# A change to a kernel

A Trainium2 kernel in raw Bass. Each change is traced through the code before it is run; then its result is given, and at the end why.

## The inputs

From the reference program:

~~~python
kernel_name = 'mk_early_fusion_d1_tok_img768_r4_9bf861'
~~~

The reference program's inputs, by name, type and shape:

~~~text
x: float32 [64, 3, 224, 224]
txt: float32 [64, 128, 192]
L0_tok_ln_w: float32 [768]
L0_tok_ln_b: float32 [768]
L0_tok_W: float32 [768, 192]
L0_tok_b: float32 [192]
L0_tok_pos_emd: float32 [1, 196, 192]
L0_attn_A_log: float32 [192, 16]
L0_attn_W_bc: float32 [32, 192]
L0_attn_b_bc: float32 [32]
L0_attn_W_1: float32 [1, 192]
L0_attn_b_1: float32 [1]
L0_attn_W_d: float32 [192, 1]
L0_attn_b_d: float32 [192]
L0_ffn_Wg: float32 [128, 192]
L0_ffn_e_bias: float32 [128]
L0_ffn_W_gate_up: float32 [128, 192, 928]
L0_ffn_W_down: float32 [128, 464, 192]
L0_ffn_Wsg: float32 [192, 928]
L0_ffn_Wsu: float32 [192, 928]
L0_ffn_Wsd: float32 [928, 192]
~~~

## The kernel

This version passes the check below. Parts that the changes do not touch are left out, as marked.

~~~python
from contextlib import ExitStack
import concourse.bass as bass
from concourse import mybir
F32 = mybir.dt.float32
BF16 = mybir.dt.bfloat16
U32 = mybir.dt.uint32
ALU = mybir.AluOpType
ACT = mybir.ActivationFunctionType
AX = mybir.AxisListType
B, L, D, N = 64, 324, 192, 16
IMG, TXT = 196, 128
PATCH, PC = 768, 6
ROWS = (98, 98, 128)
OFF = (0, 98, 196)
PAIRS = B // 2
T_ALL = B * L
LO, HI = 128, D - 128
E, CAP, TOPK = 128, 192, 6
HID, HC = 464, 116
NF = HID // HC
SHID = 928
NJ = SHID // HC
HALF = CAP // 2
SCALE = 2.5
EPS = 1e-5
BIG = 3.0e38
XW = D + 2
class Turn:
    def __init__(self, v, p, h):
        self.v, self.p, self.h = v, p, h
    @classmethod
    def fixed(cls, n):
        return cls(n, n % 2, n // 2)
    def plus(self, k):
        return Turn(self.v + k, (self.p + k) % 2, self.h + (self.p + k) // 2)
# ... lines 36 to 92 stand in the diff
    with ExitStack() as outer:
        ident = outer.enter_context(nc.sbuf_tensor("ident", [128, 128], F32))
# ... lines 95 to 99 left out
class Buffers:
    def __init__(self, nc, ctx, ident, block_end):
        sb = lambda name, shape, dt=F32: ctx.enter_context(nc.sbuf_tensor(name, shape, dt))
        self.ident, self.block_end = ident, block_end
        self.ident_bf = sb("ident_bf", [128, 128], BF16)
        self.ones = sb("ones", [128, 128])
        self.zeros = sb("zeros", [128, 2 * L])
        self.w_tok = sb("w_tok", [128, PC, D + 2])
        self.pos = sb("pos", [ROWS[0], 2, D])
        self.a_neg = sb("a_neg", [128, 2, N])
        self.wbc = sb("wbc", [128, 3, 64])
        self.bc_bias = sb("bc_bias", [32, 2])
        self.w1 = sb("w1", [128, 6, 128])
# ... lines 113 to 118 stand in the diff
        self.ws_u = sb("ws_u", [128, 3, SHID])
        self.ws_d = sb("ws_d", [HC, NJ, D])
        two = lambda name, shape, dt=F32, n=2: [sb(f"{name}{p}", shape, dt) for p in range(n)]
        self.x_in = sb("x_in", [128, 2, PC, IMG])
        self.x_sq = sb("x_sq", [128, PC, IMG])
        self.emb = sb("emb", [ROWS[0], 2, 2, 196])
        self.h = two("h", [128, 2, 3, D])
        self.h2 = two("h2_", [128, 2, 3, D])
# ... lines 127 to 129 left out
        self.ln_sq = sb("ln_sq", [128, 2, 3, D])
        self.xf = sb("xf", [128, 3, L])
        self.x2f = two("x2f", [128, 3, L])
# ... lines 133 to 139 stand in the diff
        self.b_wide = two("b_wide", [128, 3, L])
        self.state = two("state", [128, 3, L], n=4)
        self.y = two("y", [128, 3, L])
        self.th = sb("th", [HC, 2, L])
        self.ag = sb("ag", [HC, 2, L])
        self.inter = sb("inter", [HC, NJ, 2, L])
        self.gt = sb("gt", [128, 6, E])
# ... lines 147 to 150 left out
        self.cnt = sb("cnt", [E, 2 * L])
        self.run = sb("run", [E, 1])
        self.ps = ctx.enter_context(nc.psum_tensor("ps", [128, 8, 512], F32))
def prepare(nc, ctx, a, out, dram_x, b):
    sem = lambda name: ctx.enter_context(nc.semaphore(name))
    filled, made, loaded, prepared = sem("filled"), sem("made"), sem("loaded"), sem("prepared")
    mean_full, bias_full, a_exp, padded = sem("mean_full"), sem("bias_full"), sem("a_exp"), sem("padded")
    with ExitStack() as tmp:
        sb = lambda name, shape, dt=F32: tmp.enter_context(nc.sbuf_tensor(name, shape, dt))
# ... lines 160 to 175 left out
        for half in range(2):
# ... lines 177 to 190 left out
        with nc.Block() as block:
# ... lines 192 to 214 left out
            def _(dve):
                done = [0]
                def step(ins):
                    done[0] += 1
                    ins.then_inc(prepared, 1)
                    dve.wait_ge(prepared, done[0])
# ... lines 221 to 234 left out
                dve.wait_ge(bias_full, 1)
# ... lines 236 to 241 stand in the diff
                step(nc.vector.tensor_scalar(b.ws_d[:], b.ws_d[:], 0.5, None, ALU.mult))
# ... lines 243 to 247 left out
            def _(act):
# ... lines 249 to 251 left out
            def _(pe):
                pe.wait_ge(prepared, 3 + PC)
                for c in range(PC):
                    mm = nc.tensor.matmul(b.ps[:, 0, 0:D], mean_w, b.w_tok[:, c, 0:D], start=(c == 0), stop=(c == PC - 1))
                mm.then_inc(mean_full, 1)
                pe.wait_ge(prepared, 3 + 2 * PC)
                for c in range(PC):
                    wide = b.xf[:].rearrange("p a b -> p (a b)")[:, 128 * c:128 * c + ROWS[0]]
                    mm = nc.tensor.matmul(b.ps[0:ROWS[0], 1, 0:D], wide, w_raw[:, c, :], start=(c == 0), stop=(c == PC - 1))
                mm.then_inc(bias_full, 1)
def phase1(nc, ctx, a, out, dram_x, dram_cnt, ident, block_end):
    b = Buffers(nc, ctx, ident, block_end)
# ... lines 264 to 275 stand in the diff
    ln_var = [sem(f"ln{k}_var") for k in (1, 2)]
# ... lines 277 to 279 left out
    parts_ready = sem("parts_ready")
    soft_abs, soft_exp, soft_ready, du_ready = sem("soft_abs"), sem("soft_exp"), sem("soft_ready"), sem("du_ready")
    decay_ready, scan_done = sem("decay_ready"), sem("scan_done")
    b_full, b_copied, input_ready = sem("b_full"), sem("b_copied"), sem("input_ready")
    c_full, c_used, y_added = sem("c_full"), sem("c_used"), sem("y_added")
    resid_done = sem("resid_done")
    mask_ready, factor_ready, cnt_ready = sem("mask_ready"), sem("factor_ready"), sem("cnt_ready")
    g_full, th_ready, g_used = sem("g_full"), sem("th_ready"), sem("g_used")
    u_full, inter_ready, out_ready = sem("u_full"), sem("inter_ready"), sem("out_ready")
    out_stored = [sem(f"out_stored{p}") for p in range(2)]
    rows_stored, cnt_stored = sem("rows_stored"), sem("cnt_stored")
    waited = sem("waited")
    LINKS = {"emb": 7, "ln1": 7, "ln2": 7, "bc": 4, "soft": 1, "choose": 5, "weigh": 4}
    chains = {k: sem(f"chain_{k}") for k in LINKS}
    class Chain:
        def __init__(self, eng, name, t, start=0):
            self.eng, self.sem, self.base, self.n = eng, chains[name], LINKS[name] * t.v, start
        def __call__(self, ins, alone=False):
# ... lines 298 to 300 left out
            if alone:
                self.eng.sem_inc(waited, 1)
    def token_rows(dram, t, k):
        return dram[bass.ds(t.v * (2 * L), 2 * L)].rearrange("(b r) d -> r b d", b=2)[OFF[k]:OFF[k] + ROWS[k]]
# ... lines 305 to 311 stand in the diff
                        wait(sp, emb_var, t.v)
                        sp.dma_start(b.x_in[:], a["x"][bass.ds(t.v * 2, 2)].rearrange("b p c t -> p b c t")).then_inc(x_loaded, 16)
                    elif kind == "load_txt":
                        wait(sp, resid_done, t.v - 1)
                        sp.dma_start(b.h[t.p][:, :, 2, :], a["txt"][bass.ds(t.v * 2, 2)].rearrange("b r d -> r b d")).then_inc(txt_loaded[t.p], 16)
                    elif kind == "store_out":
                        sp.wait_ge(out_ready, t.v + 1)
                        for c in range(3):
                            sp.dma_start(token_rows(out, t, c), b.h2[t.p][0:ROWS[c], :, c, :]).then_inc(out_stored[t.p], 16)
                    elif kind == "store_mid":
                        sp.wait_ge(factor_ready, t.v + 1)
                        for c in range(3):
                            sp.dma_start(token_rows(dram_x, t, c), b.x2[0:ROWS[c], :, c, :]).then_inc(rows_stored, 16)
# ... lines 325 to 338 stand in the diff
                        if n == 0:
                            pool.wait_ge(du_ready, t.v + 1)
                        pool.wait_ge(b_copied, N * t.v + n + 1)
                        wait(pool, y_added, 15 * t.v + (max(n - 4, 1) if n >= 4 else n - 3))
                        nc.gpsimd.tensor_tensor(b.state[n % 4][:], b.du[t.p][:], b.b_wide[n % 2][:], ALU.mult).then_inc(input_ready, 1)
                    elif kind == "fill_c" and n > 0:
                        pool.wait_ge(c_used, N * t.v + n + 1)
                        y = b.y[t.p][:]
                        if n == 1:
                            wait(pool, resid_done, t.v - 1)
                            nc.gpsimd.tensor_tensor(y, b.state[0][:], b.state[1][:], ALU.add).then_inc(y_added, 1)
# ... lines 350 to 356 stand in the diff
                act.wait_ge(var_sem, t.v + 1)
# ... lines 358 to 368 stand in the diff
                        wait(act, scan_done, N * t.v + k - 1)
                        to = b.decay[k % 2]
                        nc.scalar.activation(to[:, 0:2, 1:L], b.delta[t.p][:, 0:2, 1:L], ACT.Exp, scale=b.a_neg[:, 0, k:k + 1])
                        nc.scalar.activation(to[:, 2, 1:L], b.delta[t.p][:, 2, 1:L], ACT.Exp, scale=b.a_neg[:, 1, k:k + 1]).then_inc(decay_ready, 1)
# ... lines 373 to 387 stand in the diff
                        m = int(kind[2]) - 1
                        act.wait_ge(ln_centered[m], t.v + 1)
# ... lines 390 to 441 stand in the diff
                s = stat[0:rows, m, :, 0:cols]
                link(nc.vector.tensor_tensor(s[:, 0, :], s[:, 5, :], s[:, 5, :], ALU.mult))
# ... lines 444 to 454 stand in the diff
                        s = b.state[k % 4][:].rearrange("p a t -> p (a t)")
                        nc.vector.tensor_tensor_scan(s, b.decay[k % 2][:].rearrange("p a t -> p (a t)"), s, 0.0,
                                                     ALU.mult, ALU.add).then_inc(scan_done, 1)
# ... lines 458 to 486 stand in the diff
                        link(nc.vector.tensor_scalar(s[:, 0, :], col(D), 1.0 / PATCH, None, ALU.mult))
# ... lines 488 to 490 left out
                    elif kind == "emb_scale":
# ... lines 492 to 495 left out
                        to = b.h[t.p][0:ROWS[0], :, 0:2, :]
# ... lines 497 to 523 left out
                    elif kind in ("ln1_scale", "ln2_scale"):
# ... lines 525 to 530 left out
                        if m == 0:
                            nc.vector.tensor_tensor(x[:, :, :, 0:LO], x[:, :, :, 0:LO], r.unsqueeze(3).broadcast_to([128, 2, 3, LO]), ALU.mult).then_inc(ln_done[m], 1)
# ... lines 533 to 541 stand in the diff
                        link(nc.vector.tensor_copy(b.mid_part[:], v))
                        nc.vector.tensor_copy(p[32:64], b.mid_part[:])
                        link(nc.vector.tensor_tensor(v, v, b.mid_part[:], ALU.subtract))
# ... lines 545 to 557 stand in the diff
                        link(nc.vector.tensor_tensor(b.ch[:], b.gt[:], b.e_bias[:].unsqueeze(1).broadcast_to([128, 6, E]), ALU.add), alone=True)
                        for c in range(6):
                            ins = nc.vector.max(b.top8[:, c, :], b.ch[:, c, :])
                        link(ins)
                        link(nc.vector.memset(b.top8[:, :, TOPK:8], -BIG), alone=True)
                        for c in range(6):
                            ins = nc.vector.match_replace(b.ch[:, c, :], b.top8[:, c, :], b.ch[:, c, :], BIG)
                        link(ins)
                        nc.vector.tensor_scalar(b.mask[:], b.ch[:], BIG / 2, None, ALU.is_ge).then_inc(mask_ready, 1)
                    elif kind == "weigh":
# ... lines 568 to 572 left out
                        link(nc.vector.tensor_scalar(den, den, 1e-20, None, ALU.add))
# ... lines 574 to 641 stand in the diff
                        x = (b.xn, b.x2)[m]
# ... lines 643 to 701 stand in the diff
    for i in range(E_FIRST, E_FROM):
# ... lines 703 to 709 left out
def phase2(nc, ctx, a, out, dram_x, dram_cnt, ident, block_end):
    sb = lambda name, shape, dt=F32: ctx.enter_context(nc.sbuf_tensor(name, shape, dt))
    sem = lambda name: ctx.enter_context(nc.semaphore(name))
    KC = D // 2
# ... lines 714 to 720 left out
    row = sb("row", [HALF, 2, E])
# ... lines 722 to 733 left out
    th = sb("e_th", [HC, 2, 2 * CAP])
    ag = sb("e_ag", [HC, 2, 2 * CAP])
    inter = sb("e_inter", [HC, 2, 2 * CAP])
    yo = two("yo", [HALF, 2, D])
    ps = ctx.enter_context(nc.psum_tensor("e_ps", [128, 8, 512], F32))
    g_ps, u_ps = ps[0:HC, 0:2, 0:2 * CAP], ps[0:HC, 2:4, 0:2 * CAP]
# ... lines 740 to 749 left out
            def step(ins):
                n[0] += 1
                ins.then_inc(found, 1)
                dve.wait_ge(found, n[0])
# ... lines 754 to 786 left out
            def body(i, todo):
                for kind, lag in todo:
                    t = i.plus(-lag)
                    if kind == "load_up":
                        wait(sp, e_u_full, t.v - 1)
                        sp.dma_start(w_up[t.p][:], a["we_up"][bass.ds(t.v, 1)].rearrange("o p c f -> p (o c) f")).then_inc(up_loaded[t.p], 16)
                    elif kind == "load_down":
                        wait(sp, down_full, t.v - 1)
                        sp.dma_start(w_down[t.p][:], a["we_down"][bass.ds(t.v, 1)].rearrange("o p c f -> p (o c) f")).then_inc(down_loaded[t.p], 16)
# ... lines 796 to 826 left out
            def body(i, todo):
                for kind, lag in todo:
                    t = i.plus(-lag)
                    if kind == "turn":
                        act.wait_ge(turn_full, t.v + 1)
                        wait(act, e_u_full, t.v - 1)
                        nc.scalar.activation(xgt[t.p][:].rearrange("p c s -> p (c s)"), ps[0:KC, 5, 0:2 * CAP], ACT.Copy).then_inc(xgt_ready, 1)
                        act.wait_ge(gate_full, t.v + 1)
                        wait(act, weight_ready, t.v)
                        nc.scalar.activation(tw[:], ps[0:HALF, 6, 0:2], ACT.Tanh, scale=0.5).then_inc(tw_ready, 1)
                    elif kind == "up_g":
                        act.wait_ge(e_g_full, t.v + 1)
                        wait(act, e_g_used, t.v)
                        nc.scalar.activation(th[:], g_ps, ACT.Tanh, scale=0.5).then_inc(e_th_ready, 1)
# ... lines 841 to 967 left out
~~~

## The check

Each version is built for the chip and then run in the instruction-level simulator with its race detector on. The run must end, and the outputs must be finite and agree with the reference within bounds. A version can fail by a data race, a semaphore race, a deadlock, NaN or inf, wrong values, a read of memory that it has not written, or a refusal by the build. The simulator fills memory that was never written with NaN and refuses most reads of bytes that still belong to an earlier tile.

## Change 1, to the kernel above

~~~diff
--- before.py
+++ after.py
@@ -36,57 +36,83 @@
 def wait(eng, sem, value):
     if not (isinstance(value, int) and value <= 0):
         eng.wait_ge(sem, value)
-def schedule():
-    ups = [[] for _ in range(N)]
-    for e in range(2 * NJ):
-        ups[4 + e * 12 // (2 * NJ)].append(("up_g" if e % 2 == 0 else "up_u", 2, e // 2))
-    slot_a = {
-        0: [("down", 3, 0)], 1: [("down", 3, 1)], 2: [("down", 3, 2), ("store_out", 3, 0)],
-        3: [("resid", 1, 0)], 4: [("resid", 1, 1)], 5: [("resid", 1, 2), ("load_txt", -1, 0), ("ln2_center", 1, 0)],
-        6: [("ln2_var", 1, 0)], 7: [("ln2_scale", 1, 0)],
-        8: [("x2_turn", 1, 0)], 9: [("x2_turn", 1, 1)], 10: [("x2_turn", 1, 2)],
-        11: [("gate", 1, 0), ("gate", 1, 1)], 12: [("choose", 1, 0)], 13: [("weigh", 1, 0)],
-        14: [("count", 1, 0)], 15: [("store_mid", 1, 0)],
-    }
-    slot_b = {
-        2: [("emb", -1, 0)], 3: [("emb", -1, 1)], 4: [("emb_stats", -1, 0), ("load_x", -2, 0)], 5: [("emb_scale", -1, 0)],
-        6: [("ln1_center", -1, 0)], 7: [("ln1_var", -1, 0)], 8: [("ln1_scale", -1, 0)],
-        9: [("x1_turn", -1, 0)], 10: [("x1_turn", -1, 1)], 11: [("x1_turn", -1, 2)],
-        12: [("bc_values", -1, 0), ("step_size", -1, 0)], 13: [("step_size", -1, 1), ("step_size", -1, 2)],
-        14: [("softplus", -1, 0)],
-    }
-    out = []
+def schedule(engine):
+    at = []
+    def put(piece, lag, k, **steps):
+        if engine in steps:
+            at.append((steps[engine], len(at), (piece, lag, k)))
     for n in range(N):
-        if n + 1 < N:
-            out.append(("decay", 0, n + 1))
-        out.append(("scan", 0, n))
-        if n + 2 < N:
-            out.append(("fill_b", 0, n + 2))
-        out += slot_a.get(n, [])
-        out.append(("fill_c", 0, n))
-        out += slot_b.get(n, []) + ups[n]
-    return out + [("decay", -1, 0), ("fill_b", -1, 0), ("fill_b", -1, 1)]
-SCHEDULE = schedule()
-MISC = {"down", "resid", "x2_turn", "gate", "count", "emb", "x1_turn", "bc_values", "step_size"}
+        b, lag = 2 * (n - 2) + 1, 0
+        if b < 0:
+            b, lag = b + 32, -1
+        put("fill_b", lag, n, pe=b, act=b + 1, pool=b + 2)
+        d, lag = (2 * n - 1.5, 0) if n else (30.5, -1)
+        put("decay", lag, n, act=d)
+        put("scan", 0, n, dve=2 * n)
+        put("fill_c", 0, n, pe=2 * n, dve=2 * n + 1, pool=2 * n + 2)
+    for k in range(3):
+        put("down_a", 3, k, pe=2 * k + 0.1)
+        put("down", 3, k, pe=2 * k + 1.1, dve=2 * k + 2.1)
+        put("resid", 1, k, pe=4.2 + k, dve=5.2 + k)
+        put("x2_turn", 1, k, pe=14.2 + k, act=15.2 + k)
+        put("x1_turn", -1, k, pe=17.2 + k, act=18.2 + k)
+        put("step_size", -1, k, pe=23.2 + k, act=24.2 + k)
+    put("store_out", 3, 0, sp=7)
+    put("load_x", -2, 0, sp=1)
+    put("load_txt", -1, 0, sp=8.4)
+    put("ln2_center", 1, 0, dve=8.3, act=9.3)
+    put("ln2_var", 1, 0, dve=10.3, act=11.3)
+    put("ln2_scale", 1, 0, dve=12.3)
+    put("emb_scale", -1, 0, dve=9.4)
+    put("ln1_center", -1, 0, dve=11.4, act=12.4)
+    put("ln1_var", -1, 0, dve=13.4, act=14.4)
+    put("ln1_scale", -1, 0, dve=15.4)
+    for k in range(2):
+        put("gate", 1, k, pe=20.3 + k, act=21.3 + k)
+        put("emb_a", -2, k, pe=8.5 + 6 * k, act=7.5 + 5.2 * k)
+        put("emb", -2, k, pe=11.5 + 6 * k, act=12.6 + 6 * k)
+    put("bc_values", -1, 0, pe=22.3, act=23.3, dve=24.3)
+    put("softplus", -1, 0, act=27.3, dve=28.3)
+    put("choose", 1, 0, dve=22.4)
+    put("weigh", 1, 0, dve=25.4)
+    put("count", 1, 0, pe=26.4, dve=27.4)
+    put("store_mid", 1, 0, sp=28.4)
+    put("emb_stats", -2, 0, dve=20.4, act=21.4)
+    for k in range(NJ):
+        for n, piece in enumerate(("up_g", "up_u")):
+            step = 6.6 + 1.6 * (2 * k + n)
+            put(piece, 2, k, pe=step, act=step + 0.9, dve=step + 1)
+    return [piece for _, _, piece in sorted(at)]
+SCHEDULE = {engine: schedule(engine) for engine in ("pe", "act", "dve", "pool", "sp")}
+WORK, SUMS = 0, 1
+BANK = {"resid": WORK, "x2_turn": WORK, "gate": WORK, "count": WORK, "x1_turn": WORK, "bc_values": WORK, "step_size": WORK,
+        "down": SUMS, "emb": SUMS}
 FIRST_BODY, LOOP_FROM, LOOP_TO, LAST_BODY = -2, 3, 29, PAIRS + 2
-def pieces(i):
-    return [x for x in SCHEDULE if 0 <= i - x[1] < PAIRS]
-def shared_bank_uses(i):
-    return sum(k in MISC for k, _, _ in pieces(i))
-def run_bodies(eng, body):
-    uses = 0
+def pieces(engine, i):
+    return [x for x in SCHEDULE[engine] if 0 <= i - x[1] < PAIRS]
+def bank_uses(i):
+    return [sum(BANK.get(kind) == bank for kind, _, _ in pieces("pe", i)) for bank in (WORK, SUMS)]
+def use_number(i, before):
+    def use(piece, k):
+        same = [x for x in pieces("pe", i) if BANK.get(x[0]) == BANK[piece]]
+        return before[BANK[piece]] + [(kind, n) for kind, _, n in same].index((piece, k)) + 1
+    return use
+def run_bodies(eng, engine, body):
+    before = [0, 0]
+    add = lambda n, times: [b + x * times for b, x in zip(before, n)]
     for i in range(FIRST_BODY, LOOP_FROM):
-        body(Turn.fixed(i), pieces(i), uses)
-        uses += shared_bank_uses(i)
-    steady = shared_bank_uses(LOOP_FROM)
+        body(Turn.fixed(i), pieces(engine, i), use_number(i, before))
+        before = add(bank_uses(i), 1)
+    steady = bank_uses(LOOP_FROM)
     with eng.Fori(0, (LOOP_TO - LOOP_FROM) // 2) as r:
         for q in range(2):
             start = Turn.fixed(LOOP_FROM + q)
-            body(Turn(start.v + 2 * r, start.p, start.h + r), pieces(LOOP_FROM), uses + q * steady + 2 * steady * r)
-    uses += steady * (LOOP_TO - LOOP_FROM)
+            so_far = [x + 2 * n * r for x, n in zip(add(steady, q), steady)]
+            body(Turn(start.v + 2 * r, start.p, start.h + r), pieces(engine, LOOP_FROM), use_number(LOOP_FROM, so_far))
+    before = add(steady, LOOP_TO - LOOP_FROM)
     for i in range(LOOP_TO, LAST_BODY + 1):
-        body(Turn.fixed(i), pieces(i), uses)
-        uses += shared_bank_uses(i)
+        body(Turn.fixed(i), pieces(engine, i), use_number(i, before))
+        before = add(bank_uses(i), 1)
 def build(nc, a, out):
     dram_x = nc.dram_tensor("token_rows", (T_ALL + CAP, XW), F32).ap()
     dram_cnt = nc.dram_tensor("running_counts", (E * B, L), F32).ap()
@@ -113,6 +139,7 @@
         self.wd = sb("wd", [128, 2])
         self.bd = sb("bd", [128, 2])
         self.pick = sb("pick", [96, 32], BF16)
+        self.pick2 = sb("pick2", [96, N, 128], BF16)
         self.wg = sb("wg", [128, 3, E])
         self.e_bias = sb("e_bias", [128, E])
         self.ws_g = sb("ws_g", [128, 3, SHID])
@@ -133,7 +160,7 @@
         self.delta = two("delta", [128, 3, L])
         self.du = two("du", [128, 3, L])
         self.soft = sb("soft", [128, 3, L])
-        self.bcv = sb("bcv", [32, 2, L])
+        self.bcv = self.ln_sq[0:32].rearrange("p b k d -> p (b k d)")[:, 0:2 * L].rearrange("p (c t) -> p c t", c=2)
         self.mid_part = sb("mid_part", [32, 2, L], BF16)
         self.parts = two("parts", [96, 2, L], BF16)
         self.decay = two("decay", [128, 3, L])
@@ -236,6 +263,10 @@
                 for k in range(2):
                     step(nc.vector.tensor_tensor(b.pos[:, k, :], b.pos[:, k, :], b.ps[0:ROWS[0], 1, 0:D], ALU.add))
                     step(nc.vector.tensor_tensor(b.pos[:, k, :], b.pos[:, k, :], b_tok, ALU.add))
+                dve.wait_ge(made, 5)
+                for half in range(2):
+                    step(nc.vector.tensor_copy(b.pick2[:, :, HI * half:HI * half + HI],
+                                               b.pick[:, N * half:N * half + N].unsqueeze(2).broadcast_to([96, N, HI])))
                 dve.wait_ge(a_exp, 1)
                 step(nc.vector.tensor_scalar(b.a_neg[:], b.a_neg[:], -1.0, None, ALU.mult))
                 step(nc.vector.scalar_tensor_tensor(b.bd[:], b.wd[:], b1, b.bd[:], ALU.mult, ALU.add))
@@ -264,12 +295,14 @@
     prepare(nc, ctx, a, out, dram_x, b)
     sem = lambda name: ctx.enter_context(nc.semaphore(name))
     ps, stat = b.ps, b.stat
-    wide = ps[:, 0:3, 0:L]
-    g_ps, u_ps = ps[0:HC, 3:5, 0:L], ps[0:HC, 5:7, 0:L]
-    misc = ps[:, 7, :]
+    flat = ps[:].rearrange("p b c -> p (b c)")
+    b_bank, c_bank = 0, 2 * 512
+    gu_ps = ps[0:HC, 4:6, 0:L]
+    work, sums = ps[:, 6, :], ps[:, 7, :]
     x_loaded, sq_ready, sq_used = sem("x_loaded"), sem("sq_ready"), sem("sq_used")
     txt_loaded = [sem(f"txt_loaded{p}") for p in range(2)]
-    misc_full, misc_free = sem("misc_full"), sem("misc_free")
+    work_full, work_free = sem("work_full"), sem("work_free")
+    sums_full, sums_free = sem("sums_full"), sem("sums_free")
     emb_var, emb_log, emb_r0, emb_done = sem("emb_var"), sem("emb_log"), sem("emb_r0"), sem("emb_done")
     ln_centered = [sem(f"ln{k}_centered") for k in (1, 2)]
     ln_squared = [sem(f"ln{k}_squared") for k in (1, 2)]
@@ -305,7 +338,7 @@
     with nc.Block() as block:
         @block.sync
         def _(sp):
-            def body(i, todo, uses):
+            def body(i, todo, use):
                 for kind, lag, k in todo:
                     t = i.plus(-lag)
                     if kind == "load_x":
@@ -325,14 +358,14 @@
                         sp.wait_ge(cnt_ready, t.v + 1)
                         sp.dma_start(dram_cnt.rearrange("(e b) l -> e b l", e=E)[:, bass.ds(t.v * 2, 2), :],
                                      b.cnt[:].rearrange("e (b l) -> e b l", b=2)).then_inc(cnt_stored, 16)
-            run_bodies(sp, body)
+            run_bodies(sp, "sp", body)
             for p in range(2):
                 sp.wait_ge(out_stored[p], 48 * PAIRS // 2)
             sp.wait_ge(rows_stored, 48 * PAIRS)
             sp.wait_ge(cnt_stored, 16 * PAIRS)
         @block.gpsimd
         def _(pool):
-            def body(i, todo, uses):
+            def body(i, todo, use):
                 for kind, lag, n in todo:
                     t = i.plus(-lag)
                     if kind == "fill_b":
@@ -350,7 +383,7 @@
                         else:
                             pool.wait_ge(y_added, 15 * t.v + n - 1)
                             nc.gpsimd.tensor_tensor(y, y, b.state[n % 4][:], ALU.add).then_inc(y_added, 1)
-            run_bodies(pool, body)
+            run_bodies(pool, "pool", body)
         @block.scalar
         def _(act):
             def rsqrt_guess(m, rows, cols, var_sem, log_sem, out_sem, t):
@@ -358,11 +391,9 @@
                 nc.scalar.activation(stat[0:rows, m, 5, 0:cols], stat[0:rows, m, 4, 0:cols], ACT.Ln).then_inc(log_sem, 1)
                 act.wait_ge(log_sem, t.v + 1)
                 nc.scalar.activation(stat[0:rows, m, 5, 0:cols], stat[0:rows, m, 5, 0:cols], ACT.Exp, scale=-0.5).then_inc(out_sem, 1)
-            def body(i, todo, uses):
+            def body(i, todo, use):
                 for kind, lag, k in todo:
                     t = i.plus(-lag)
-                    if kind in MISC:
-                        uses = uses + 1
                     if kind == "decay":
                         if k == 0:
                             act.wait_ge(du_ready, t.v + 1)
@@ -373,15 +404,16 @@
                     elif kind == "fill_b":
                         act.wait_ge(b_full, N * t.v + k + 1)
                         wait(act, input_ready, N * t.v + k - 1)
-                        nc.scalar.activation(b.b_wide[k % 2][:], wide, ACT.Copy).then_inc(b_copied, 1)
-                    elif kind == "emb":
+                        nc.scalar.activation(b.b_wide[k % 2][:].rearrange("p a t -> p (a t)"), flat[:, b_bank:b_bank + 3 * L], ACT.Copy).then_inc(b_copied, 1)
+                    elif kind == "emb_a":
                         act.wait_ge(x_loaded, 16 * t.v + 16)
                         wait(act, sq_used, 2 * t.v + k)
                         nc.scalar.activation(b.x_sq[:], b.x_in[:, k], ACT.Square).then_inc(sq_ready, 1)
-                        act.wait_ge(misc_full, uses)
+                    elif kind == "emb":
+                        act.wait_ge(sums_full, use(kind, k))
                         if k == 0:
                             wait(act, emb_done, t.v)
-                        nc.scalar.activation(b.emb[:, k].rearrange("p a b -> p (a b)"), misc[0:ROWS[0], 0:392], ACT.Copy).then_inc(misc_free, 1)
+                        nc.scalar.activation(b.emb[:, k].rearrange("p a b -> p (a b)"), sums[0:ROWS[0], 0:392], ACT.Copy).then_inc(sums_free, 1)
                     elif kind == "emb_stats":
                         rsqrt_guess(0, ROWS[0], 4, emb_var, emb_log, emb_r0, t)
                     elif kind in ("ln1_center", "ln2_center"):
@@ -390,52 +422,52 @@
                         if m == 0:
                             wait(act, ln_var[1], t.v - 1)
                         else:
-                            wait(act, ln_var[0], min(t.v + 2, PAIRS) if isinstance(t.v, int) else t.v + 2)
+                            wait(act, parts_ready, min(t.v + 2, PAIRS) if isinstance(t.v, int) else t.v + 2)
                         centered = b.xn[:] if m == 0 else b.x2[:, :, :, 0:D]
                         nc.scalar.activation(b.ln_sq[:], centered, ACT.Square).then_inc(ln_squared[m], 1)
                     elif kind in ("ln1_var", "ln2_var"):
                         m = int(kind[2]) - 1
                         rsqrt_guess(m + 1, 128, 6, ln_var[m], ln_log[m], ln_r0[m], t)
                     elif kind == "x1_turn":
-                        act.wait_ge(misc_full, uses)
+                        act.wait_ge(work_full, use(kind, k))
                         if k == 0:
                             wait(act, du_ready, t.v)
-                        nc.scalar.activation(b.xf[:, k, :], misc[:, 0:L], ACT.Copy).then_inc(misc_free, 1)
+                        nc.scalar.activation(b.xf[:, k, :], work[:, 0:L], ACT.Copy).then_inc(work_free, 1)
                     elif kind == "x2_turn":
-                        act.wait_ge(misc_full, uses)
+                        act.wait_ge(work_full, use(kind, k))
                         if k == 0:
                             wait(act, u_full, NJ * (t.v - 1))
-                        nc.scalar.activation(b.x2f[t.p][:, k, :], misc[:, 0:L], ACT.Copy).then_inc(misc_free, 1)
+                        nc.scalar.activation(b.x2f[t.p][:, k, :], work[:, 0:L], ACT.Copy).then_inc(work_free, 1)
                     elif kind == "bc_values":
-                        act.wait_ge(misc_full, uses)
+                        act.wait_ge(work_full, use(kind, k))
                         wait(act, parts_ready, t.v)
-                        nc.scalar.activation(b.bcv[:, 0, :], misc[0:32, 0:L], ACT.Identity, bias=b.bc_bias[:, 0:1])
-                        nc.scalar.activation(b.bcv[:, 1, :], misc[32:64, 0:L], ACT.Identity, bias=b.bc_bias[:, 1:2]).then_inc(misc_free, 1)
+                        nc.scalar.activation(b.bcv[:, 0, :], work[0:32, 0:L], ACT.Identity, bias=b.bc_bias[:, 0:1])
+                        nc.scalar.activation(b.bcv[:, 1, :], work[32:64, 0:L], ACT.Identity, bias=b.bc_bias[:, 1:2]).then_inc(work_free, 1)
                     elif kind == "step_size":
                         col = 1 if k == 2 else 0
-                        act.wait_ge(misc_full, uses)
+                        act.wait_ge(work_full, use(kind, k))
                         if k == 0:
                             wait(act, du_ready, t.v)
                             wait(act, decay_ready, N * (t.v - 1))
                         scale, bias = b.wd[:, col:col + 1], b.bd[:, col:col + 1]
-                        nc.scalar.activation(b.soft[:, k, :], misc[:, 0:L], ACT.Abs, scale=scale, bias=bias).then_inc(soft_abs, 1)
-                        nc.scalar.activation(b.delta[t.p][:, k, :], misc[:, 0:L], ACT.Relu, scale=scale, bias=bias).then_inc(misc_free, 1)
+                        nc.scalar.activation(b.soft[:, k, :], work[:, 0:L], ACT.Abs, scale=scale, bias=bias).then_inc(soft_abs, 1)
+                        nc.scalar.activation(b.delta[t.p][:, k, :], work[:, 0:L], ACT.Relu, scale=scale, bias=bias).then_inc(work_free, 1)
                     elif kind == "softplus":
                         act.wait_ge(soft_abs, 3 * t.v + 3)
                         nc.scalar.activation(b.soft[:], b.soft[:], ACT.Exp, scale=-1.0).then_inc(soft_exp, 1)
                         act.wait_ge(soft_exp, t.v + 1)
                         nc.scalar.activation(b.soft[:], b.soft[:], ACT.Ln, bias=1.0).then_inc(soft_ready, 1)
                     elif kind == "gate":
-                        act.wait_ge(misc_full, uses)
+                        act.wait_ge(work_full, use(kind, k))
                         if k == 0:
                             wait(act, factor_ready, t.v)
-                        nc.scalar.activation(b.gt[0:98, 3 * k:3 * k + 2, :], misc[0:98, 0:256].rearrange("p (k e) -> p k e", k=2), ACT.Tanh, scale=0.5)
-                        nc.scalar.activation(b.gt[:, 3 * k + 2, :], misc[:, 256:384], ACT.Tanh, scale=0.5).then_inc(misc_free, 1)
+                        nc.scalar.activation(b.gt[0:98, 3 * k:3 * k + 2, :], work[0:98, 0:256].rearrange("p (k e) -> p k e", k=2), ACT.Tanh, scale=0.5)
+                        nc.scalar.activation(b.gt[:, 3 * k + 2, :], work[:, 256:384], ACT.Tanh, scale=0.5).then_inc(work_free, 1)
                     elif kind == "up_g":
                         act.wait_ge(g_full, NJ * t.v + k + 1)
                         wait(act, g_used, NJ * t.v + k)
-                        nc.scalar.activation(b.th[:], g_ps, ACT.Tanh, scale=0.5).then_inc(th_ready, 1)
-            run_bodies(act, body)
+                        nc.scalar.activation(b.th[:], gu_ps, ACT.Tanh, scale=0.5).then_inc(th_ready, 1)
+            run_bodies(act, "act", body)
         @block.vector
         def _(dve):
             def newton(m, rows, cols, link):
@@ -444,11 +476,9 @@
                 link(nc.vector.scalar_tensor_tensor(s[:, 1, :], s[:, 0, :], -0.5, s[:, 4, :], ALU.mult, ALU.mult))
                 link(nc.vector.scalar_tensor_tensor(s[:, 3, :], s[:, 1, :], 1.5, s[:, 5, :], ALU.add, ALU.mult))
                 return s[:, 3, :]
-            def body(i, todo, uses):
+            def body(i, todo, use):
                 for kind, lag, k in todo:
                     t = i.plus(-lag)
-                    if kind in MISC:
-                        uses = uses + 1
                     if kind == "scan":
                         dve.wait_ge(decay_ready, N * t.v + k + 1)
                         dve.wait_ge(input_ready, N * t.v + k + 1)
@@ -458,29 +488,30 @@
                     elif kind == "fill_c":
                         dve.wait_ge(c_full, N * t.v + k + 1)
                         dve.wait_ge(scan_done, N * t.v + k + 1)
-                        nc.vector.tensor_tensor(b.state[k % 4][:], b.state[k % 4][:], wide, ALU.mult).then_inc(c_used, 1)
+                        s = b.state[k % 4][:].rearrange("p a t -> p (a t)")
+                        nc.vector.tensor_tensor(s, s, flat[:, c_bank:c_bank + 3 * L], ALU.mult).then_inc(c_used, 1)
                     elif kind == "down":
-                        dve.wait_ge(misc_full, uses)
+                        dve.wait_ge(sums_full, use(kind, k))
                         r, to = ROWS[k], b.h2[t.p]
-                        ins = nc.vector.tensor_tensor(to[0:r, :, k, :], to[0:r, :, k, :], misc[0:r, 0:2 * D].rearrange("p (b d) -> p b d", b=2), ALU.add)
-                        ins.then_inc(misc_free, 1)
+                        ins = nc.vector.tensor_tensor(to[0:r, :, k, :], to[0:r, :, k, :], sums[0:r, 0:2 * D].rearrange("p (b d) -> p b d", b=2), ALU.add)
+                        ins.then_inc(sums_free, 1)
                         if k == 2:
-                            dve.wait_ge(misc_free, uses)
+                            dve.wait_ge(sums_free, use(kind, k))
                             nc.vector.memset(stat[0:1, 0, 2, 4:5], 0.0).then_inc(out_ready, 1)
                     elif kind == "resid":
-                        dve.wait_ge(misc_full, uses)
+                        dve.wait_ge(work_full, use(kind, k))
                         if k == 0:
                             wait(dve, out_stored[t.p], 48 * t.h)
                         r = ROWS[k]
                         nc.vector.tensor_tensor(b.h2[t.p][0:r, :, k, 0:LO], b.h[t.p][0:r, :, k, 0:LO],
-                                                misc[0:r, 0:2 * LO].rearrange("p (b d) -> p b d", b=2), ALU.add)
+                                                work[0:r, 0:2 * LO].rearrange("p (b d) -> p b d", b=2), ALU.add)
                         nc.vector.tensor_tensor(b.h2[t.p][0:r, :, k, LO:D], b.h[t.p][0:r, :, k, LO:D],
-                                                misc[0:r, 2 * LO:2 * LO + 2 * HI].rearrange("p (b d) -> p b d", b=2), ALU.add).then_inc(misc_free, 1)
+                                                work[0:r, 2 * LO:2 * LO + 2 * HI].rearrange("p (b d) -> p b d", b=2), ALU.add).then_inc(work_free, 1)
                         if k == 2:
-                            dve.wait_ge(misc_free, uses)
+                            dve.wait_ge(work_free, use(kind, k))
                             nc.vector.memset(stat[0:1, 0, 2, 5:6], 0.0).then_inc(resid_done, 1)
                     elif kind == "emb_stats":
-                        dve.wait_ge(misc_free, uses)
+                        dve.wait_ge(sums_free, use("emb", 1))
                         link = Chain(dve, "emb", t)
                         col = lambda c: b.emb[:, :, :, c:c + 1].rearrange("p b k c -> p (b k) c")[:, :, 0]
                         s = stat[0:ROWS[0], 0, :, 0:4]
@@ -533,9 +564,9 @@
                         else:
                             nc.vector.tensor_tensor(x[:, :, :, 0:D], x[:, :, :, 0:D], r.unsqueeze(3).broadcast_to([128, 2, 3, D]), ALU.mult).then_inc(ln_done[m], 1)
                     elif kind == "bc_values":
-                        dve.wait_ge(misc_free, uses)
+                        dve.wait_ge(work_free, use(kind, k))
                         wait(dve, c_full, N * (t.v - 1))
-                        p, v = b.parts[t.p], b.bcv[:]
+                        p, v = b.parts[t.p], b.bcv
                         link = Chain(dve, "bc", t)
                         link(nc.vector.tensor_copy(p[0:32], v))
                         link(nc.vector.tensor_tensor(v, v, p[0:32], ALU.subtract))
@@ -545,13 +576,13 @@
                         nc.vector.tensor_copy(p[64:96], v).then_inc(parts_ready, 1)
                     elif kind == "softplus":
                         dve.wait_ge(soft_ready, t.v + 1)
-                        dve.wait_ge(misc_free, uses)
+                        dve.wait_ge(work_free, use("step_size", 2))
                         wait(dve, input_ready, N * (t.v - 1))
                         link = Chain(dve, "soft", t)
                         link(nc.vector.tensor_tensor(b.delta[t.p][:], b.delta[t.p][:], b.soft[:], ALU.add))
                         nc.vector.tensor_tensor(b.du[t.p][:], b.delta[t.p][:], b.xf[:], ALU.mult).then_inc(du_ready, 1)
                     elif kind == "choose":
-                        dve.wait_ge(misc_free, uses)
+                        dve.wait_ge(work_free, use("gate", 1))
                         wait(dve, cnt_ready, t.v)
                         link = Chain(dve, "choose", t)
                         link(nc.vector.tensor_scalar(b.gt[:], b.gt[:], 0.5, 0.5, ALU.mult, ALU.add))
@@ -574,68 +605,65 @@
                         link(nc.vector.reciprocal(b.top8[:, :, 1], den))
                         nc.vector.tensor_scalar(b.x2[:, :, :, D], b.top8[:, :, 1].rearrange("p (b k) -> p b k", b=2), SCALE / 4, None, ALU.mult).then_inc(factor_ready, 1)
                     elif kind == "count":
-                        dve.wait_ge(misc_full, uses)
+                        dve.wait_ge(work_full, use(kind, k))
                         wait(dve, cnt_ready, t.v)
                         wait(dve, cnt_stored, 16 * t.v)
-                        nc.vector.tensor_tensor_scan(b.cnt[:], misc.bitcast(BF16)[:, 0:2 * L], b.zeros[:], b.run[:, 0:1], ALU.add, ALU.add).then_inc(misc_free, 1)
-                        dve.wait_ge(misc_free, uses)
+                        nc.vector.tensor_tensor_scan(b.cnt[:], work.bitcast(BF16)[:, 0:2 * L], b.zeros[:], b.run[:, 0:1], ALU.add, ALU.add).then_inc(work_free, 1)
+                        dve.wait_ge(work_free, use(kind, k))
                         nc.vector.tensor_copy(b.run[:], b.cnt[:, 2 * L - 1:2 * L])
                         nc.vector.tensor_copy(b.block_end[:, bass.ds(t.v * 2, 2)], b.cnt[:, L - 1:2 * L:L]).then_inc(cnt_ready, 1)
                     elif kind == "up_g":
                         dve.wait_ge(th_ready, NJ * t.v + k + 1)
                         wait(dve, inter_ready, NJ * t.v + k)
-                        nc.vector.scalar_tensor_tensor(b.ag[:], b.th[:], 1.0, g_ps, ALU.add, ALU.mult).then_inc(g_used, 1)
+                        nc.vector.scalar_tensor_tensor(b.ag[:], b.th[:], 1.0, gu_ps, ALU.add, ALU.mult).then_inc(g_used, 1)
                     elif kind == "up_u":
                         dve.wait_ge(u_full, NJ * t.v + k + 1)
                         dve.wait_ge(g_used, NJ * t.v + k + 1)
                         if k == 0:
                             wait(dve, out_ready, t.v)
-                        nc.vector.tensor_tensor(b.inter[:, k], b.ag[:], u_ps, ALU.mult).then_inc(inter_ready, 1)
-            run_bodies(dve, body)
+                        nc.vector.tensor_tensor(b.inter[:, k], b.ag[:], gu_ps, ALU.mult).then_inc(inter_ready, 1)
+            run_bodies(dve, "dve", body)
         @block.tensor
         def _(pe):
             def both(to, weights, tiles, batch, cols):
                 nc.tensor.matmul(to, weights[:, 0, cols], tiles[:, batch, :], start=True, stop=False)
                 return nc.tensor.matmul(to, weights[:, 1 + batch, cols], tiles[:, 2, :], start=False, stop=True)
-            def spread(t, n, c):
-                rhs = b.parts[t.p][:, c, :]
-                for q in range(2):
-                    nc.tensor.matmul(ps[:, q, 0:L], b.pick[:, 16 * q + n:16 * q + n + 1].broadcast_to([96, 128]), rhs, start=True, stop=True)
-                for q in range(2):
-                    mm = nc.tensor.matmul(ps[HI * q:HI * q + HI, 2, 0:L], b.pick[:, 16 * q + n:16 * q + n + 1].broadcast_to([96, HI]), rhs, start=True, stop=True)
-                return mm
-            def body(i, todo, uses):
+            def spread(t, n, c, bank):
+                rhs, edge = b.parts[t.p][:, c, :], 512 - L
+                row = lambda q: b.pick[:, 16 * q + n:16 * q + n + 1].broadcast_to([96, 128])
+                to = lambda first, last: flat[:, bank + first:bank + last]
+                nc.tensor.matmul(to(0, L), row(0), rhs, start=True, stop=True)
+                nc.tensor.matmul(to(L, 512), row(1), rhs[:, 0:edge], start=True, stop=True)
+                nc.tensor.matmul(to(512, 2 * L), row(1), rhs[:, edge:L], start=True, stop=True)
+                return nc.tensor.matmul(to(2 * L, 3 * L), b.pick2[:, n, :], rhs, start=True, stop=True)
+            def body(i, todo, use):
                 for kind, lag, k in todo:
                     t = i.plus(-lag)
-                    if kind in MISC:
-                        wait(pe, misc_free, uses)
-                        uses = uses + 1
+                    if BANK.get(kind) == WORK:
+                        wait(pe, work_free, use(kind, k) - 1)
+                    elif kind in ("down_a", "emb_a"):
+                        wait(pe, sums_free, use(kind[:-2], k) - 1)
                     if kind == "fill_b":
                         if k == 0:
                             pe.wait_ge(parts_ready, t.v + 1)
-                        if k in (1, 2):
-                            pe.wait_ge(b_copied, N * t.v + k)
-                        else:
-                            wait(pe, c_used, N * t.v + (k - 2 if k else 0))
-                        spread(t, k, 0).then_inc(b_full, 1)
+                        wait(pe, b_copied, N * t.v + k)
+                        spread(t, k, 0, b_bank).then_inc(b_full, 1)
                     elif kind == "fill_c":
-                        if k + 2 < N:
-                            pe.wait_ge(b_copied, N * t.v + k + 3)
-                        else:
-                            pe.wait_ge(c_used, N * t.v + k)
-                        spread(t, k, 1).then_inc(c_full, 1)
-                    elif kind == "down":
+                        wait(pe, c_used, N * t.v + k)
+                        spread(t, k, 1, c_bank).then_inc(c_full, 1)
+                    elif kind in ("down_a", "down"):
                         pe.wait_ge(inter_ready, NJ * (t.v + 1))
-                        for q in range(2):
-                            for j in range(NJ):
-                                mm = nc.tensor.matmul(misc[0:ROWS[k], D * q:D * q + D], b.inter[:, j, q, OFF[k]:OFF[k] + ROWS[k]], b.ws_d[:, j, :],
-                                                      start=(j == 0), stop=(j == NJ - 1))
-                        mm.then_inc(misc_full, 1)
+                        q = 0 if kind == "down_a" else 1
+                        for j in range(NJ):
+                            mm = nc.tensor.matmul(sums[0:ROWS[k], D * q:D * q + D], b.inter[:, j, q, OFF[k]:OFF[k] + ROWS[k]], b.ws_d[:, j, :],
+                                                  start=(j == 0), stop=(j == NJ - 1))
+                        if q == 1:
+                            mm.then_inc(sums_full, 1)
                     elif kind == "resid":
                         pe.wait_ge(y_added, 15 * (t.v + 1))
                         for q in range(3):
-                            mm = nc.tensor.transpose(misc[0:ROWS[k], 128 * q:128 * q + 128], b.y[t.p][:, q, OFF[k]:OFF[k] + ROWS[k]], b.ident[:])
-                        mm.then_inc(misc_full, 1)
+                            mm = nc.tensor.transpose(work[0:ROWS[k], 128 * q:128 * q + 128], b.y[t.p][:, q, OFF[k]:OFF[k] + ROWS[k]], b.ident[:])
+                        mm.then_inc(work_full, 1)
                     elif kind in ("x1_turn", "x2_turn"):
                         m = int(kind[1]) - 1
                         pe.wait_ge(ln_done[m], t.v + 1)
@@ -643,59 +671,60 @@
                         for c in range(3):
                             r = ROWS[c]
                             source = x[0:r, k, c, 0:LO] if k < 2 else b.xm[m][0:r, c].rearrange("p b d -> p (b d)")
-                            mm = nc.tensor.transpose(misc[:, OFF[c]:OFF[c] + r], source, b.ident[0:r, 0:r])
-                        mm.then_inc(misc_full, 1)
+                            mm = nc.tensor.transpose(work[:, OFF[c]:OFF[c] + r], source, b.ident[0:r, 0:r])
+                        mm.then_inc(work_full, 1)
                     elif kind == "gate":
                         for c in range(3):
-                            to, at = misc[0:ROWS[c], E * c:E * c + E], slice(OFF[c], OFF[c] + ROWS[c])
+                            to, at = work[0:ROWS[c], E * c:E * c + E], slice(OFF[c], OFF[c] + ROWS[c])
                             nc.tensor.matmul(to, b.x2f[t.p][:, k, at], b.wg[:, 0, :], start=True, stop=False)
                             mm = nc.tensor.matmul(to, b.x2f[t.p][:, 2, at], b.wg[:, 1 + k, :], start=False, stop=True)
-                        mm.then_inc(misc_full, 1)
+                        mm.then_inc(work_full, 1)
                     elif kind == "count":
                         pe.wait_ge(mask_ready, t.v + 1)
-                        turned = misc.bitcast(BF16)
+                        turned = work.bitcast(BF16)
                         for q in range(2):
                             for c in range(3):
                                 r = ROWS[c]
                                 mm = nc.tensor.transpose(turned[:, L * q + OFF[c]:L * q + OFF[c] + r], b.mask[0:r, 3 * q + c, :], b.ident_bf[0:r, 0:r])
-                        mm.then_inc(misc_full, 1)
-                    elif kind == "emb":
+                        mm.then_inc(work_full, 1)
+                    elif kind in ("emb_a", "emb"):
                         pe.wait_ge(sq_ready, 2 * t.v + k + 1)
-                        for c in range(2):
-                            at = slice(98 * c, 98 * c + 98)
-                            for f in range(PC):
-                                mm = nc.tensor.matmul(misc[0:98, 196 * c + D + 2:196 * c + D + 4], b.x_sq[:, f, at], b.ones[:, 0:2], start=(f == 0), stop=(f == PC - 1))
-                            if c == 1:
-                                mm.then_inc(sq_used, 1)
-                            for f in range(PC):
-                                mm = nc.tensor.matmul(misc[0:98, 196 * c:196 * c + D + 2], b.x_in[:, k, f, at], b.w_tok[:, f, :], start=(f == 0), stop=(f == PC - 1))
-                        mm.then_inc(misc_full, 1)
+                        c = 0 if kind == "emb_a" else 1
+                        at = slice(98 * c, 98 * c + 98)
+                        for f in range(PC):
+                            mm = nc.tensor.matmul(sums[0:98, 196 * c + D + 2:196 * c + D + 4], b.x_sq[:, f, at], b.ones[:, 0:2], start=(f == 0), stop=(f == PC - 1))
+                        if c == 1:
+                            mm.then_inc(sq_used, 1)
+                        for f in range(PC):
+                            mm = nc.tensor.matmul(sums[0:98, 196 * c:196 * c + D + 2], b.x_in[:, k, f, at], b.w_tok[:, f, :], start=(f == 0), stop=(f == PC - 1))
+                        if c == 1:
+                            mm.then_inc(sums_full, 1)
                     elif kind == "bc_values":
                         for q in range(3):
-                            mm = nc.tensor.matmul(misc[0:64, 0:L], b.wbc[:, q, :], b.xf[:, q, :], start=(q == 0), stop=(q == 2))
-                        mm.then_inc(misc_full, 1)
+                            mm = nc.tensor.matmul(work[0:64, 0:L], b.wbc[:, q, :], b.xf[:, q, :], start=(q == 0), stop=(q == 2))
+                        mm.then_inc(work_full, 1)
                     elif kind == "step_size":
                         terms = (((0, 0), (3, 2)), ((0, 1), (4, 2)), ((1, 0), (2, 1), (5, 2)))[k]
                         for n, (w, q) in enumerate(terms):
-                            mm = nc.tensor.matmul(misc[:, 0:L], b.w1[:, w, :], b.xf[:, q, :], start=(n == 0), stop=(n == len(terms) - 1))
-                        mm.then_inc(misc_full, 1)
+                            mm = nc.tensor.matmul(work[:, 0:L], b.w1[:, w, :], b.xf[:, q, :], start=(n == 0), stop=(n == len(terms) - 1))
+                        mm.then_inc(work_full, 1)
                     elif kind == "up_g":
                         pe.wait_ge(factor_ready, t.v + 1)
-                        wait(pe, g_used, NJ * t.v + k)
+                        wait(pe, inter_ready, NJ * t.v + k)
                         for q in range(2):
-                            mm = both(ps[0:HC, 3 + q, 0:L], b.ws_g, b.x2f[t.p], q, slice(HC * k, HC * k + HC))
+                            mm = both(gu_ps[:, q, :], b.ws_g, b.x2f[t.p], q, slice(HC * k, HC * k + HC))
                         mm.then_inc(g_full, 1)
                     elif kind == "up_u":
-                        wait(pe, inter_ready, NJ * t.v + k)
+                        pe.wait_ge(g_used, NJ * t.v + k + 1)
                         for q in range(2):
-                            mm = both(ps[0:HC, 5 + q, 0:L], b.ws_u, b.x2f[t.p], q, slice(HC * k, HC * k + HC))
+                            mm = both(gu_ps[:, q, :], b.ws_u, b.x2f[t.p], q, slice(HC * k, HC * k + HC))
                         mm.then_inc(u_full, 1)
-            run_bodies(pe, body)
+            run_bodies(pe, "pe", body)
 EXPERT_ORDER = [
     ("load_up", -1), ("token", -2), ("row", -3), ("up_g", 0), ("down", 1), ("load_down", -1),
     ("up_u", 0), ("scatter", 1), ("turn", -1),
 ]
-E_FIRST, E_FROM, E_TO, E_LAST = -3, 1, 125, E
+E_FIRST, E_FROM, E_TO, E_LAST = -3, 3, 125, E
 def run_experts(eng, body):
     def todo(i):
         return [x for x in EXPERT_ORDER if 0 <= i - x[1] < E]
~~~

### Trace

1. Hunks in order.
 - `schedule(engine)` replaces the common order. Each engine now gets its own list sorted by step, and `use_number` numbers the uses of the two banks `WORK` and `SUMS` by PE's list.
 - New SBUF `pick2` [96,16,128] bf16. `bcv` becomes a view of `ln_sq[0:32]`.
 - `prepare` gains two DVE copies into `pick2`.
 - PSUM is replanned: B spread in banks 0-1, C spread in 2-3, `gu_ps` in 4-5, `work` in 6, `sums` in 7. `misc_full/free` become `work_*` and `sums_*`.
 - SP and Pool: signatures only. ACT: `emb` split into `emb_a`/`emb`, and the ln2 guard moves to `parts_ready`.
 - DVE: banks and use numbers renamed, `fill_c` and `up_*` operands changed.
 - PE: `spread` in four matmuls, `down`/`emb` halved, waits of `fill_*` and `up_*` changed.
 - `E_FROM` goes from 1 to 3.

2. Spread shapes. `to(0, L)` is 324 columns of bank 0. `to(L, 512)` takes 188 columns, `to(512, 2 * L)` takes 136, `to(2 * L, 3 * L)` ends at 972 < 1024. No matmul crosses a bank, and for `c_bank` the same offsets fall in banks 2-3. `pick2[:, n, :]` carries column n in lanes 0-63 and 16+n in 64-127, matching the old two half-partition matmuls. The copy reads `[96, N, HI]` into the same shape. Who raises `made` to 5 is left out.

3. Bank ownership. B: PE waits `b_copied >= 16t+k`, so k=0 of pair 1 needs all 16 copies of pair 0. C: `wait(pe, c_used, N * t.v + k)` means every earlier product is finished. gu: `up_g` k waits `inter_ready >= 8t+k`, ACT reads after `g_full`, DVE after `th_ready`, and `up_u` overwrites after `g_used >= 8t+k+1`. Each access of banks 0-5 is ordered by a completion increment.

4. `bcv` over `ln_sq`: 648 of 1152 elements on 32 partitions. Can `Square` overwrite `bcv` while DVE still splits it? In body i, ln2_center (pair i-1) waits `parts_ready >= i+1`, the split of pair i. ln1_center (pair i+1) waits `ln_var[1] >= i`, which follows it. In body 0 that wait is zero and is skipped, but ACT has already passed `b_full >= 1`, and PE raised that after `parts_ready >= 1`. Pair 0's split is therefore finished; the suspicion closes there.

5. Use numbers. PE order on `sums`: down_a0 0.1, down0 1.1, down_a1 2.1, down1 3.1, down_a2 4.1, down2 5.1, emb_a0 8.5, emb0 11.5, emb_a1 14.5, emb1 17.5. Each `_a` piece waits for use-1 frees, each second half raises `sums_full`. In a steady body the uses are down 1-3 and emb 4-5, and ACT's and DVE's `use(kind, k)` index the same PE list. `work`: resid, x2_turn, x1_turn, gate, bc_values, step_size, count, likewise serial.

6. Separate engine orders raise the question of whether any wait needs a piece standing later in the waiter's own queue. A wait on an earlier body is harmless; waits inside one body are safe where the producer has a smaller step. Scan chain: `fill_b` n is at PE 2n-3, ACT 2n-2, Pool 2n-1, scan 2n, `fill_c` PE 2n, DVE 2n+1, Pool 2n+2. Decay n at 2n-1.5 needs scan n-2 at 2n-4. All increase.

7. Shared expert: `up_g` k is at PE 6.6+3.2k, ACT 7.5+3.2k, DVE 7.6+3.2k; `up_u` at PE 8.2+3.2k, DVE 9.2+3.2k, and the next `up_g` at 9.8+3.2k. Increasing. `up_u` k=0 waits `out_ready >= t.v`, which means down k=2 of the previous pair in the same body (6.1 < 9.2). That holds as far as the numbers go.

8. `resid` waits next. DVE k=0 executes `wait(dve, out_stored[t.p], 48 * t.h)`, with `put("resid", 1, k, pe=4.2 + k, dve=5.2 + k)`. `h2` is `two`, hence two buffers. Body 3 has `Turn.fixed(3)`: v=3, p=1, h=1. For resid, `plus(-1)` gives v=2, p=0, h=1, so the wait is `out_stored[0] >= 48`.

9. Who supplies those 48? `store_out` pair 0 has lag 3, so it stands in body 3: three DMAs of 16 on `out_stored[0]`. No earlier body holds a `store_out`. SP first executes `sp.wait_ge(out_ready, t.v + 1)`, i.e. `out_ready >= 1`. That first increment comes from DVE `down` with k == 2, pair 0, also lag 3 and body 3.

10. DVE's order in body 3 from the steps: scan0 0, fill_c0 1, scan1 2, down0 2.1, fill_c1 3, scan2 4, down1 4.1, fill_c2 5, resid0 5.2, scan3 6, down2 6.1, resid1 6.2. `down` k=2 is at `dve=2*k+2.1` = 6.1, after resid0 at 5.2. The DVE instruction stream is in order, and a wait that is not met stops it. resid0 waits for the store, the store for `out_ready`, and `out_ready` for down2 behind resid0.

11. Could `wait` skip it? The value is `48 * t.h`; in the loop `h` is `start.h + r`, with h=1 after the lag and r=0, giving 48. It is either symbolic or positive, so `wait_ge` is emitted. In bodies 1 and 2 resid has t.v=0 and 1 with h=0, the wait is skipped, and nothing shows before. Replaced order: slots 0-2 held the three downs and `store_out`, slot 3 the first resid, so the circle was absent.

12. Remaining places. `pick2` adds 4096 bytes per partition and `bcv` gives back 2592: a small growth. emb at lag -2: ACT emb0 at 12.6 waits `emb_done >= t.v`, served by emb_scale of the pair before at 9.4. load_x waits `emb_var` from the previous body. `E_FROM` 3 leaves 122 middle bodies, an even number; the rest of that loop is left out.

13. Forecast: the visible memory and bank accesses are ordered, and bodies -2 to 2 meet no fault. At the first trip of the loop, body 3, DVE halts at resid0 on `out_stored[0] >= 48`, which only a later instruction of its own queue can bring about. The circle is certain on every schedule, so a deadlock is expected.

Verdict before the run: it deadlocks (chance of passing: 3 in 100).

### Result

The version deadlocked.

~~~text
DeadlockException: Deadlock detected!
simulate(): machine quiescent with 7 timeline(s) still parked — deadlock:
  Core 0: SP waits for DVE, DVE waits for SP.
  The program has branches, so an instruction said to be still to come may never run.
  Core 0: SP is stuck at I-10666 (FusedRegOps, just before kernel.py:353): out_ready (Sem155) is 0 and must be >= 1. DVE I-3903 (Memset, kernel.py:500) would add 1, but comes 7 instructions after I-3891, where DVE is stuck; 7 more instructions would add to it.
  Core 0: DVE is stuck at I-3891 (TensorTensor, kernel.py:506): out_stored0 (Sem156) is 0 and must be >= 48. SP I-309 (DMACopy, kernel.py:353) would add 16, but comes 1 instruction after I-10666, where SP is stuck; 11 more instructions would add to it.
  Core 0: ACT is stuck at I-2012 (EventSemaphore, just before kernel.py:469): g_full (Sem150) is 8 and must be >= 9. PE I-6968 (Matmult, kernel.py:630) would add 1, but comes 18 instructions after I-6945, where PE is stuck; 55 more instructions would add to it.
  Core 0: PL is stuck at I-809 (RegisterAlu, just before kernel.py:385): c_used (Sem144) is 51 and must be >= 52. DVE I-3854 (TensorTensor, kernel.py:492) adds 1 on each pass of its loop, and DVE is stuck in that loop at I-3891; 79 more instructions would add to it.
  Core 0: PE is stuck at I-6945 (EventSemaphore, just before kernel.py:665): work_free (Sem114) is 46 and must be >= 47. DVE I-3892 (TensorTensor, kernel.py:508) would add 1, but comes 1 instruction after I-3891, where DVE is stuck; 81 more instructions would add to it.
~~~

## Trying a fix

Steps 8 to 10 found it: DVE at I-3891 needs out_stored0 >= 48 while SP at I-10666 needs out_ready >= 1, which Memset I-3903 adds after I-3891. The third down and store_out must precede resid0; advancing them leaves resid and its dependants where they are.

~~~diff
--- before.py
+++ after.py
@@ -52,11 +52,11 @@
         put("fill_c", 0, n, pe=2 * n, dve=2 * n + 1, pool=2 * n + 2)
     for k in range(3):
-        put("down_a", 3, k, pe=2 * k + 0.1)
-        put("down", 3, k, pe=2 * k + 1.1, dve=2 * k + 2.1)
+        put("down_a", 3, k, pe=1.5 * k + 0.1)
+        put("down", 3, k, pe=1.5 * k + 0.7, dve=1.5 * k + 1.2)
         put("resid", 1, k, pe=4.2 + k, dve=5.2 + k)
         put("x2_turn", 1, k, pe=14.2 + k, act=15.2 + k)
         put("x1_turn", -1, k, pe=17.2 + k, act=18.2 + k)
         put("step_size", -1, k, pe=23.2 + k, act=24.2 + k)
-    put("store_out", 3, 0, sp=7)
+    put("store_out", 3, 0, sp=4.7)
     put("load_x", -2, 0, sp=1)
     put("load_txt", -1, 0, sp=8.4)
~~~

DVE now places the downs at 1.2, 2.7 and 4.2, before resid0 at 5.2; PE produces at 0.7, 2.2 and 3.7. PE's next down_a, at 1.6 or 3.1, follows the freeing addition. SP's order and the five sums uses stay unchanged, and no memory is added. Recounted waits show no further circle in printed code. The remaining risk is a hidden race or a left-out wait in later bodies or the expert loop. Chance of passing: 85 in 100.

The patched version passed the check.

The run confirms that the circle is gone and that no further fault shows in the simulator; the patched version was not run on a chip. The patch cures the fault and adds no wait. It gives up some spacing between the downs, which stand 1.5 steps apart instead of 2. The `sp=4.7` edit leaves SP's order as it was, so only the `down_a` and `down` steps change a queue. The printed code shows no other place to mend.

## Why change 1 failed

A wait must not need a later instruction of its own queue, even when the increment comes through another engine. The rule follows from the in-order queues in the code. Before the change one common list put the downs and the store in front of the first resid on every engine. The Trainium skill's page on debugging hangs names unsatisfiable waits as a hang, so a chip would stop too (not run).

The trace in hindsight. Steps 8 to 10 decided it, and they hold. `c_used` 51 is 48 plus fill_c 0 to 2, which places DVE in body 3 just after fill_c2, as step 10 listed. The failing run stopped too early to settle the `bcv` alias of step 4; the patched version keeps that alias and passed. Step 2 left `made` to unprinted lines and step 12 left the expert loop there; the patched version passed with both unchanged.

To carry over. When a common piece order is split into separate per-engine orders, check each wait whose increment passes through another engine: its origin on the waiter's own queue must stand earlier. A wait for the full count of increments that several pieces add is met only when the last of them has arrived.
